# A change to a kernel

A Trainium2 kernel in raw Bass. Each change is traced through the code before it is run; then its result is given, and at the end why.

## The inputs

From the reference program:

~~~python
kernel_name = 'mk_decoder_preln_d1_seqx_r8_14fb7f'
~~~

The reference program's inputs, by name, type and shape:

~~~text
x: float32 [8, 128, 256]
ctx_2048: float32 [8, 128, 256]
mask_Bx1x2048_fk1: float32 [8, 1, 256]
L0_attn_w_qkv: float32 [768, 256]
L0_attn_w_out: float32 [256, 256]
L0_attn_w_c1: float32 [64, 256]
L0_attn_w_c2: float32 [1, 64]
L0_xattn_Wq: float32 [128, 128]
L0_xattn_bq: float32 [128]
L0_xattn_Wk: float32 [128, 128]
L0_xattn_bk: float32 [128]
L0_xattn_Wv: float32 [128, 128]
L0_xattn_bv: float32 [128]
L0_ffn_expert_bias: float32 [8]
L0_ffn_gate_w: float32 [8, 256]
L0_ffn_w1: float32 [8, 128, 256]
L0_ffn_w2: float32 [8, 256, 128]
L0_ffn_w3: float32 [8, 128, 256]
L0_ffn_sw1: float32 [128, 256]
L0_ffn_sw2: float32 [256, 128]
L0_ffn_sw3: float32 [128, 256]
~~~

## The kernel

This version passes the check below. Parts that the changes do not touch are left out, as marked.

~~~python
from contextlib import ExitStack
import concourse.bass as bass
from concourse import mybir
import numpy as np
F32 = mybir.dt.float32
BF16 = mybir.dt.bfloat16
ALU = mybir.AluOpType
ACT = mybir.ActivationFunctionType
AX = mybir.AxisListType
P = 128
B, D = 8, 256
PAIRS = B // 2
H = 16
HD1, HD2 = D // H, P // H
E = 8
# ... lines 16 to 26 left out
HALF, U = P // 2, H // 2
# ... lines 28 to 31 left out
UP0, UP1, MISC, DOWN = 4, 5, 6, 7
PV, SEL = UP0, UP1
KEY_BANK, VALUE_BANK = 2, 3
BOTH, FIRST, SECOND = slice(0, 2), slice(0, 1), slice(1, 2)
TURN0, TURN1 = PAIRS - 1, PAIRS
def columns(batches):
    return slice(P * batches.start, P * batches.stop)
class Banks:
    def __init__(self, turn, up, logits, gates, down):
# ... lines 41 to 47 stand in the diff
        return Banks(MISC, (MISC, SEL), MISC, DOWN, DOWN)
    return Banks(UP0, (UP0, UP1), UP0, DOWN, DOWN)
PAIR_BANKS = (0, 2, MISC)
SELF_BANKS = (DOWN, MISC)
# ... lines 52 to 58 stand in the diff
def wait(engine, sem, count):
    if count > 0:
        engine.wait_ge(sem, count)
def out_bank(j):
    return MISC if j else 1
def query_bank(c):
    return MISC if c else KEY_BANK
def place_bank(i, a):
    return (0, 2)[a] if i == PAIRS - 1 else SEL
# ... lines 68 to 82 left out
def decoder(nc, x, ctx_in, mask, wqkv, wout, wq, wk, wv, bq, bk, bv, ebias, gate, w13, w2,
            cos, sin, keep_qk, keep_kq, ident, lower, out):
    with ExitStack() as stack:
# ... lines 86 to 89 left out
        ps = stack.enter_context(nc.psum_tensor("ps", [P, 8, 512], F32))
# ... lines 91 to 102 left out
        id_f = sb("id_f", [P, P])
# ... lines 104 to 136 left out
        stack2 = [[sb(f"stack2_{p}{n}", [P, U, 2, D], BF16) for n in "qk"] for p in range(2)]
# ... lines 138 to 155 left out
        gates = sb("gates", [P, 2, E])
        gT = sb("gT", [E, D])
        g_bc = sb("g_bc", [P, E, D])
# ... lines 159 to 245 left out
        exp2 = sem("exp2")
# ... lines 247 to 249 left out
        x2_chain = sem("x2_chain")
# ... lines 251 to 258 left out
        gates_ready = sem("gates_ready")
        g_ps = sem("g_ps")
        gT_sb = sem("gT_sb")
        spread_ps = sem("spread_ps")
        spread_sb = sem("spread_sb")
# ... lines 264 to 266 left out
        u_ready = sem("u_ready")
# ... lines 268 to 274 left out
        def x2_read(turn):
            return 3 * turn + 2
# ... lines 277 to 285 left out
        def _(sp):
# ... lines 287 to 290 left out
            def load_masks(i):
                sp.dma_start(m_bc[:, i % 3], mask[2 * i:2 * i + 2].rearrange("a o t -> o a t").broadcast_to([P, 2, D])
# ... lines 293 to 314 left out
            def cross_mask_rows(i):
                for n in range(2):
                    for s in range(2):
                        rows = d_mrow[n, i, s].rearrange("j d a t -> (j d) (a t)").rearrange("r (o n) -> r o n", o=1)
                        sp.dma_start(stack2[i % 2][n][MASK_SLOTS[s]::STEP2].rearrange("r u a t -> r u (a t)"),
                                     rows.broadcast_to([2 * HD2, U, 2 * D])).then_inc(mask2_ld[i % 2], 16)
            def cross_max(i, a):
                sp.wait_ge(mT2_sb, 2 * i + a + 1)
                for half in range(2):
                    first = HALF * half + MAX_ROW2
                    sp.dma_start(stack2[i % 2][0][first:first + 2 * STEP2 + 1:STEP2, :, a, :],
                                 mT2[HALF * half:HALF * half + 3 * U, a, :]).then_inc(mrow2_ld[a], 16)
# ... lines 327 to 332 left out
            def gates_store(turn, batches=BOTH):
                cols = columns(batches)
                sp.wait_ge(gT_sb, turn + 1)
                sp.dma_start(d_gates[:, cols], gT[:, cols]).then_inc(g_st, 16)
            def gates_load(turn, batches=BOTH):
                cols = columns(batches)
                sp.wait_ge(g_st, 16 * (turn + 1))
                for q in range(E // 2):
                    rows = d_gates[2 * q:2 * q + 2, cols].rearrange("(o e) t -> o e t", o=1)
                    sp.dma_start(g_bc[:, 2 * q:2 * q + 2, cols],
                                 rows.broadcast_to([P, 2, cols.stop - cols.start])).then_inc(g_ld[q], 16)
# ... lines 344 to 351 left out
            def body(i, has_experts, has_self, has_next):
# ... lines 353 to 355 left out
                if has_experts:
                    gates_store(f)
                if has_next:
                    self_part(s, 1)
                if has_experts:
                    gates_load(f)
                if has_next:
                    self_part(s, 2)
                cross_max(i, 0)
# ... lines 365 to 382 left out
                cross_max(i, 1)
# ... lines 384 to 386 left out
            sp.dma_start(id_f[:], ident).then_inc(ld_ident, 16)
# ... lines 388 to 416 left out
            for i in range(1, PAIRS - 2):
                body(i, True, True, True)
            body(PAIRS - 2, True, True, False)
            cross_max(PAIRS - 1, 0)
            gates_store(PAIRS - 2)
# ... lines 422 to 429 stand in the diff
        @block.tensor
        def _(pe):
            def self_turn(j):
                pe.wait_ge(xn1_ready, j + 1)
                wait(pe, rope_read, 2 * min(j, 2))
                wait(pe, o2_sb, 2 * (j - 2))
                for k in range(KT):
                    for a in range(2):
                        mm = pe.transpose(ps[:, UP0, D * k + P * a:D * k + P * (a + 1)],
                                          xn1[:, a, P * k:P * (k + 1)], id_f[:])
                mm.then_inc(xT1_ps, 1)
            def self_project(j, n):
# ... lines 442 to 444 left out
                elif n == 1:
                    pe.wait_ge(v1_ready, j + 1)
                elif j == 1:
                    pe.wait_ge(rope_read, 1)
                elif j == 2:
                    pe.wait_ge(attn_ready, 1)
                else:
                    pe.wait_ge(x2_chain, x2_read(2 * (j - 3) + 1))
# ... lines 453 to 467 left out
            def self_max_scores(j, c):
# ... lines 469 to 473 left out
                elif c == 1:
                    if j == 0:
                        pe.wait_ge(v1_ready, 1)
                    elif j == 1:
# ... lines 478 to 497 left out
            def self_exp_scores(j, c, banks):
# ... lines 499 to 502 left out
                elif c >= len(banks):
# ... lines 504 to 513 left out
            def self_values(j, c):
# ... lines 515 to 520 left out
                for n in range(4):
                    mm = pe.matmul(ps[32 * n:32 * n + 32, DOWN, P * g:P * (g + 1)], v1[:, j % 2, a, 4 * g + n, :],
                                   prob1[:, c % 2, P * n:P * (n + 1)], start=True, stop=True)
                mm.then_inc(values1, 1)
            def self_place(j, a):
# ... lines 526 to 528 left out
                elif j == 0:
                    pe.wait_ge(rope_read, 3)
                elif j + 1 < PAIRS:
                    pe.wait_ge(rope_read, 2 * j + 3)
                else:
                    pe.wait_ge(x2_chain, x2_read(2 * (j - 2) + 1))
                for q in range(2):
                    for parity in range(2):
                        mm = pe.matmul(ps[HALF * parity:HALF * (parity + 1), (SEL, MISC)[a], D * q:D * (q + 1)],
# ... lines 538 to 566 left out
            def cross_max_scores(i, a, u, pair):
# ... lines 568 to 583 left out
                if i == PAIRS - 1:
                    if a == 0 and u == 0:
                        pe.wait_ge(mT2_sb, 2 * i)
                    elif a == 0 and u > 5:
                        pe.wait_ge(exp2, 16 * i + u - 7)
                    else:
                        pe.wait_ge(max2_done, 16 * i + U * a + u)
                elif a == 0 and u < 2:
                    wait(pe, exp2, 16 * i - 1 + u if i else 0)
                elif a == 0 or u < 5:
                    pe.wait_ge(max2_done, 16 * i + U * a + u - 1 + (a and u == 4))
                if a == 1 and u > 4 and i < PAIRS - 1:
                    pe.wait_ge(exp2, 16 * i + u - 4)
# ... lines 597 to 603 left out
            def cross_turn_max(i, a):
                pe.wait_ge(mparts2_ready, 2 * i + a + 1)
                mT = ps[:, turn_bank(i, a), :].bitcast(BF16)
                for t in range(2):
                    mm = pe.transpose(mT[:, P * t:P * (t + 1)], mparts2[:, a, t], id_b[:])
                mm.then_inc(mT2_ps, 1)
            def cross_exp_scores(i, a, u, pair):
                p = i % 2
                if u == 0:
                    pe.wait_ge(mrow2_ld[a], 32 * (i + 1))
                if i == PAIRS - 1:
                    if a == 0 and u == 0:
                        pe.wait_ge(mT2_sb, 2 * i + 1)
                    elif a == 0:
# ... lines 618 to 628 stand in the diff
                    pe.wait_ge(max2_done, 16 * i + 11)
                elif u < 5 and u != 1:
                    pe.wait_ge(max2_done, 16 * i + (13, 14, 16)[u - 2])
                elif u > 4:
                    pe.wait_ge(exp2, 16 * i + u - 1)
                for t in range(2):
                    for half in range(2):
                        rows = slice(HALF * half, HALF * (half + 1))
                        mm = pe.matmul(ps[:, PAIR_BANKS[pair] + half, D * t:D * (t + 1)],
                                       stack2[p][1][rows, u, a, P * t:P * (t + 1)],
                                       stack2[p][0][rows, u, a, :], start=True, stop=True)
                mm.then_inc(scores_b2, 1)
            def cross_values(i, a, g, t):
                if t == 0:
                    pe.wait_ge(exp2, 16 * i + U * a + 2 * g + 2)
                    if g == 0:
                        pe.wait_ge(v2_ready, i + 1)
                        if a == 1:
                            pe.wait_ge(o2_sb, 2 * i + 1)
                        elif i == 0:
                            pe.wait_ge(rope_read, 6)
                        elif i < PAIRS - 1:
                            pe.wait_ge(u_ready, 9 * i)
                        else:
                            pe.wait_ge(o2_sb, 2 * i)
                windows = v2[:, 2 * a + t].rearrange("p h c -> p (h c)")
                for n in range(4):
                    h = 4 * g + n
                    first = 32 * h - HD2 * (g % 2)
                    mm = pe.matmul(ps[32 * n:32 * n + 32, PV, D * (g // 2):D * (g // 2 + 1)],
                                   windows[:, first:first + 32], prob[:, h % 8, D * t:D * (t + 1)],
                                   start=(g % 2 == 0 and t == 0), stop=(g % 2 == 1 and t == 1), skip_group_check=True)
                if t == 1:
                    mm.then_inc(values2, 1)
            def cross_place(i, a):
                pe.wait_ge(o2_sb, 2 * i + a + 1)
                if a == 1 and i < PAIRS - 1:
                    pe.wait_ge(x2_chain, x2_read(2 * i))
                elif a == 1:
                    pe.wait_ge(exp2, 16 * PAIRS)
                elif i == PAIRS - 1:
                    pe.wait_ge(exp2, 16 * i + U)
                elif i == 0:
                    pe.wait_ge(attn_ready, 3)
                else:
                    pe.wait_ge(u_ready, 9 * i)
                for q in range(2):
                    for g in range(2):
                        mm = pe.matmul(ps[HALF * g:HALF * (g + 1), place_bank(i, a), D * q:D * (q + 1)],
                                       own2[:, q], o2[:, g, :], start=True, stop=True)
                mm.then_inc(placed2, 1)
            def experts_turn(i, batches=BOTH):
                bank, rows = banks_of(i, batches), range(batches.start, batches.stop)
                if batches == BOTH:
                    if i + 3 < PAIRS:
                        pe.wait_ge(rope_read, 2 * (i + 4))
                    elif i + 2 < PAIRS:
# ... lines 686 to 688 left out
                elif batches == FIRST:
                    pe.wait_ge(exp2, 16 * (PAIRS - 1) + U)
                else:
                    pe.wait_ge(exp2, 16 * PAIRS)
                pe.wait_ge(xn3_ready, i + 1)
                for k in range(KT):
                    for a in rows:
                        mm = pe.transpose(ps[:, bank.turn, D * k + P * a:D * k + P * (a + 1)],
                                          xn3[:, a, P * k:P * (k + 1)], id_f[:])
                mm.then_inc(xT3_ps, 1)
            def experts_score(i, batches=BOTH):
# ... lines 700 to 708 left out
            def expert_up(i, n, batches=BOTH):
                e, u, cols = ORDER[n], 9 * i + n, columns(batches)
                if n > 1:
                    pe.wait_ge(u_ready, u - 1)
                if u == 0:
                    pe.wait_ge(ld_experts, 16 * 6)
                if n == 0:
                    pe.wait_ge(ez_ready, i + 1)
                    wait(pe, u_ready, 9 * i)
                if n == 1 and batches == BOTH:
                    if i + 2 < PAIRS:
# ... lines 720 to 727 stand in the diff
                    for k in range(KT):
                        mm = pe.matmul(ps[:, banks_of(i, batches).up[n % 2], D * w + cols.start:D * w + cols.stop],
                                       w13_sb[:, e, k, w, :], xn3T[:, k, cols], start=(k == 0), stop=(k == KT - 1))
                mm.then_inc(up, 1)
            def experts_gates(i, batches=BOTH):
                pe.wait_ge(gates_ready, i + 1)
# ... lines 734 to 753 stand in the diff
                    mm = pe.matmul(ps[:, banks_of(i, batches).down, D * a:D * (a + 1)], hT[:, n % 2, P * a:P * (a + 1)],
                                   w2_sb[:, e, :], start=(n == 0 and a == batches.start), stop=(n == E),
                                   skip_group_check=True)
                mm.then_inc(down, 1)
            def body(i, has_experts, has_self, has_next):
                j, s, f = i + 1, i + 2, i - 1
                order = LEAD if i else LATE
                for step in range(9):
                    if step == 0:
                        for u in order[0]:
                            cross_max_scores(i, 0, u, u % 2)
# ... lines 765 to 768 left out
                    if has_experts and step == 0:
                        cross_place(f, 1)
                    if has_self and step > 0:
                        self_values(j, step - 1)
                    if step > 0:
                        for u in order[step]:
                            cross_max_scores(i, 0, u, u % 2)
# ... lines 776 to 789 left out
                if has_experts:
                    expert_up(f, 0)
                    experts_gates(f)
                    expert_up(f, 1)
                for k in range(E + 2):
                    if has_experts and k + 2 <= E:
                        expert_up(f, k + 2)
                    if k == 0:
                        cross_turn_max(i, 0)
# ... lines 799 to 805 left out
                    if 3 < k < 8:
                        cross_max_scores(i, 1, k - 4, k % 2)
                    if has_experts and k > 0:
                        expert_down(f, k - 1)
                for n, (kind, u, pair) in enumerate(JOBS):
                    if (kind, u) == ("exp", 1):
# ... lines 812 to 815 left out
                    if kind == "exp":
                        cross_exp_scores(i, 0, u, pair)
                        if u >= 2:
                            cross_values(i, 0, (u - 2) // 2, u % 2)
                    else:
                        cross_max_scores(i, 1, u, pair)
                    if (kind, u) == ("exp", 5):
                        cross_turn_max(i, 1)
                for t in range(2):
                    cross_values(i, 0, 3, t)
                for u in range(U + 2):
                    if u < U:
                        cross_exp_scores(i, 1, u, u % 2)
                    if has_next and u < 8:
                        self_max_scores(s, u)
                    if u >= 2:
                        cross_values(i, 1, (u - 2) // 2, u % 2)
                    if u == 2:
                        cross_place(i, 0)
                    if has_self and not has_next:
                        for n in EARLY[u]:
                            cross_max_scores(j, 0, n, 2)
# ... lines 838 to 875 left out
            cross_place(last - 1, 1)
            cross_max_scores(last, 0, 6, 0)
            cross_max_scores(last, 0, 7, 1)
            experts_turn(last - 1)
            experts_score(last - 1)
            cross_turn_max(last, 0)
            cross_max_scores(last, 1, 0, 1)
            expert_up(last - 1, 0)
            experts_gates(last - 1)
            expert_up(last - 1, 1)
# ... lines 886 to 917 stand in the diff
                if k == 0:
                    cross_place(last, 1)
                if k > 0:
                    expert_down(TURN0, k - 1, FIRST)
                if k == 4:
                    experts_turn(TURN1, SECOND)
                if k == 5:
                    experts_score(TURN1, SECOND)
# ... lines 926 to 932 stand in the diff
                if k > 0:
                    expert_down(TURN1, k - 1, SECOND)
        @block.scalar
        def _(act):
            def self_tokens(j):
                act.wait_ge(xT1_ps, j + 1)
                wait(act, up, 9 * (j - 3))
                act.copy(xn1T[:].rearrange("p k s -> p (k s)"), ps[:, UP0, :]).then_inc(xT1_sb, 1)
            def self_values_copy(j):
# ... lines 942 to 945 left out
                act.copy(v1[:, j % 2, :, :, 0:HD1], ps[:, UP0 if j else MISC, :].rearrange("p (a h d) -> p a h d", a=2, h=H)
                         ).then_inc(v1_ready, 1)
            def self_high(j):
                act.wait_ge(rope_done, 2 * j + 2)
                wait(act, stack1_ld, N_STACK1 * j)
                act.copy(parts1[:, 0], qk1[:]).then_inc(high1, 1)
            def self_mid(j):
                act.wait_ge(rest1_ready, j + 1)
                act.copy(parts1[:, 1], qk1[:]).then_inc(mid1, 1)
            def self_turn_max(j):
                act.wait_ge(mT1_ps, j + 1)
                act.copy(mT1[:], ps[0:3 * H, MISC, :].bitcast(BF16)[:, 0:D]).then_inc(mT1_sb, 1)
# ... lines 958 to 962 left out
            def self_out(j, a):
                act.wait_ge(values1, 8 * j + 4 * a + 4)
                wait(act, placed1, 2 * (j - 1) + a + 1)
                act.copy(o1[:, :, P * a:P * (a + 1)], ps[:, DOWN, :].rearrange("p (g s) -> p g s", g=4)
                         ).then_inc(o1_sb, 1)
            def turn_max(i, a):
                act.wait_ge(mT2_ps, 2 * i + a + 1)
                wait(act, mrow2_ld[a], 32 * i)
                act.copy(mT2[:, a, :], ps[:, turn_bank(i, a), :].bitcast(BF16)[:, 0:D]).then_inc(mT2_sb, 1)
            def exponential(i, a, u, pair):
                n = U * a + u
                act.wait_ge(scores_b2, 16 * i + n + 1)
                if n % 2 == 0:
                    wait(act, values2, 8 * i + n // 2 - 1)
                bank = PAIR_BANKS[pair]
                act.activation(prob[:, 2 * (u % 4):2 * (u % 4) + 2, :], ps[:, bank:bank + 2, :], ACT.Exp).then_inc(exp2, 1)
            def cross_out(i, a):
                act.wait_ge(values2, 8 * i + 4 * a + 4)
                wait(act, placed2, 2 * i + a)
                act.copy(o2[:].rearrange("p g s -> p (g s)"), ps[:, PV, :]).then_inc(o2_sb, 1)
            def cross_high(c, n):
# ... lines 984 to 988 left out
                act.copy(parts2[:, 0], qk2[:]).then_inc(high2[n], 1)
            def cross_mid(c, n):
                act.wait_ge(rest2_ready[n], c + 1)
                act.copy(parts2[:, 1], qk2[:]).then_inc(mid2[n], 1)
            def experts_tokens(i, batches=BOTH):
                cols = columns(batches)
                act.wait_ge(xT3_ps, i + 1)
                act.copy(xn3T[:, :, cols],
                         ps[:, banks_of(i, batches).turn, :].rearrange("p (k s) -> p k s", k=KT)[:, :, cols]
                         ).then_inc(xT3_sb, 1)
            def experts_logits(i, batches=BOTH):
                act.wait_ge(logits, i + 1)
                act.activation(ez[:, batches, :].rearrange("p a e -> p (a e)"),
                               ps[:, banks_of(i, batches).logits, E * batches.start:E * batches.stop], ACT.Exp, scale=-1.0
                               ).then_inc(ez_ready, 1)
            def tanh_up(i, n, batches=BOTH):
                cols = columns(batches)
# ... lines 1006 to 1011 stand in the diff
                act.copy(gT[:, cols], ps[0:E, banks_of(i, batches).gates, D + cols.start:D + cols.stop]).then_inc(gT_sb, 1)
            def body(i, has_experts, has_self, has_next):
                j, s, f = i + 1, i + 2, i - 1
                if has_experts:
                    cross_out(f, 1)
# ... lines 1017 to 1025 left out
                if has_experts:
                    experts_tokens(f)
# ... lines 1028 to 1031 left out
                if has_experts:
                    experts_logits(f)
                if has_next:
                    self_mid(s)
                if has_experts:
                    experts_gates(f)
                for k in range(E + 1):
                    if has_experts:
                        tanh_up(f, k)
                    if k == 0:
                        turn_max(i, 0)
# ... lines 1043 to 1050 left out
                for kind, u, pair in JOBS:
                    if kind == "exp":
                        exponential(i, 0, u, pair)
                    if (kind, u) == ("exp", 5):
                        turn_max(i, 1)
                cross_out(i, 0)
                for u in range(U):
                    exponential(i, 1, u, u % 2)
# ... lines 1059 to 1072 left out
            act.dma_start(bv_sb[:], bv.broadcast_to([P, P])).then_inc(ld_cross, 16)
# ... lines 1074 to 1076 left out
            act.dma_start(ebias_sb[:], ebias.broadcast_to([P, E])).then_inc(ld_gate, 16)
            act.dma_start(gate_sb[:], gate.rearrange("(k p) n -> p k n", p=P)).then_inc(ld_gate, 16)
            act.dma_start(lower_sb[:].rearrange("p e f -> p (e f)"), lower.broadcast_to([P, E * E])).then_inc(ld_gate, 16)
# ... lines 1080 to 1098 left out
            last = PAIRS - 1
            cross_out(last - 1, 1)
            experts_tokens(last - 1)
            experts_logits(last - 1)
            turn_max(last, 0)
# ... lines 1104 to 1121 stand in the diff
                    cross_out(last, 1)
# ... lines 1123 to 1132 stand in the diff
        def _(pool):
            nc.gpsimd.memset(minus_half[:], -0.5).then_inc(small_fills, 1)
            def inverse_deviation(which, turn):
                pool.wait_ge(var_ready[which], turn + 1)
                nc.gpsimd.tensor_tensor(rstd[:], var_eps[:], minus_half[:], ALU.pow).then_inc(rstd_ready[which], 1)
            def self_sine(j):
                for n in range(2):
                    pool.wait_ge(rope_read, 2 * j + n + 1)
                    part = swapped[:, n, :].rearrange("p (g s) -> p g s", g=4)
                    nc.gpsimd.tensor_tensor(part, part, sin_sb[:].rearrange("p (o s) -> p o s", o=1)
                                            .broadcast_to([P, 4, P]), ALU.mult).then_inc(sin_done, 1)
            def cross_mask_values(c):
                pool.wait_ge(v2t_ready, c + 1)
                wait(pool, values2, 8 * c)
                for n in range(4):
                    keep = m_col[:, c % 3, n // 2, n % 2:n % 2 + 1].rearrange("p (o u) -> p o u", o=1)
                    ins = nc.gpsimd.tensor_tensor(v2[:, n, :, 0:HD2], v2t[:, n, :].rearrange("p (h d) -> p h d", h=H),
                                                  keep.broadcast_to([P, H, HD2]), ALU.mult)
# ... lines 1151 to 1156 left out
            def expert_product(i, n, batches=BOTH):
                u, cols = 9 * i + n, columns(batches)
                pool.wait_ge(u_ready, u + 1)
# ... lines 1160 to 1218 left out
            nc.gpsimd.tensor_copy(own1[:].rearrange("p q (n d) -> p q n d", n=4),
                                  id_f[:].rearrange("p (n q d) -> p q n d", n=4, q=2)).then_inc(owns, 1)
            for q in range(2):
                nc.gpsimd.tensor_copy(own2[:, q].rearrange("p (j n d) -> p j n d", j=2, n=4),
                                      id_f[:].rearrange("p (n q j d) -> p q j n d", n=4, q=2, j=2)[:, q]).then_inc(owns, 1)
# ... lines 1224 to 1237 left out
            body(0, False, True, True)
            for i in range(1, PAIRS - 2):
                body(i, True, True, True)
            body(PAIRS - 2, True, True, False)
            cross_mask_values(PAIRS - 1)
# ... lines 1243 to 1249 stand in the diff
                if n == 3:
                    inverse_deviation(2, TURN1)
            for n in range(E + 1):
                expert_product(TURN1, n, SECOND)
        @block.vector
        def _(dve):
            v = nc.vector
            ln = [Chain(dve, s, 2) for s in (ln1_chain, ln2_chain, ln3_chain)]
            def layer_norm(which, turn, src, xn, ready, batches=BOTH):
# ... lines 1259 to 1275 left out
            def mask_rows():
# ... lines 1277 to 1295 left out
                for c in range(3):
                    src = mrow_q[:, c:c + 1, :]
                    ins = v.tensor_copy(mrow_k[:, 3 + 3 * c:6 + 3 * c, :], src.broadcast_to([B, 3, D]))
# ... lines 1299 to 1315 left out
            def self_rope(j, n):
                dve.wait_ge(proj1, 2 * j + n + 1)
                v.tensor_tensor(qk1[:, n, :].rearrange("p (g s) -> p g s", g=4),
                                ps[:, (UP1, UP0)[n], :].rearrange("p (g s) -> p g s", g=4),
                                cos_sb[:].rearrange("p (o s) -> p o s", o=1).broadcast_to([P, 4, P]), ALU.mult)
                v.stream_shuffle(swapped[:, n, :], ps[:, (UP1, UP0)[n], :], [lane ^ U for lane in range(32)]
# ... lines 1322 to 1337 left out
            def self_normalise(j, a):
                cols = slice(P * a, P * (a + 1))
                own = ps[:, (SEL, MISC)[a], :].rearrange("p (q c s) -> p q c s", q=2, c=KT)
# ... lines 1341 to 1350 left out
            x2c = Chain(dve, x2_chain, 3)
# ... lines 1352 to 1372 left out
            def cross_value_bias(c):
                dve.wait_ge(v2_proj, c + 1)
                wait(dve, v2_ready, c)
                v.tensor_tensor(v2t[:], ps[:, VALUE_BANK, :].rearrange("p (n c) -> p n c", n=4),
                                bv_sb[:].rearrange("p (o c) -> p o c", o=1).broadcast_to([P, 4, P]), ALU.add
                                ).then_inc(v2t_ready, 1)
            def cross_max(i, a, u, pair):
                bank = PAIR_BANKS[pair]
                dve.wait_ge(scores_a2, 16 * i + U * a + u + 1)
                v.tensor_reduce(max2[:, a].rearrange("p t (j u) -> p j t u", j=2)[:, :, :, u],
                                ps[:, bank:bank + 2, :].rearrange("p j (t s) -> p j t s", t=2), AX.X, ALU.max
                                ).then_inc(max2_done, 1)
            def cross_max_parts(i, a):
                dve.wait_ge(max2_done, 16 * i + U * (a + 1))
                if i == 0 and a == 0:
                    dve.wait_ge(fills2, 3)
                parts = mparts2[:, a].rearrange("p t (j r) -> p (t j) r", j=2)
                max_parts(mp2, 2 * i + a, max2[:, a].rearrange("p t (j u) -> p (t j) u", j=2),
                          mrest2[:, a].rearrange("p t (j u) -> p (t j) u", j=2),
                          [parts[:, :, U * c:U * (c + 1)] for c in range(3)], mparts2_ready)
# ... lines 1393 to 1403 left out
            def experts_norm(i, batches=BOTH):
                p = (PAIRS - 1 if batches == SECOND else i) % 3
                dve.wait_ge(x2_ready, 2 * PAIRS if batches == SECOND else 2 * i + batches.stop)
                if batches == BOTH:
                    dve.wait_ge(xT1_ps, min(i + 4, PAIRS))
                layer_norm(2, i, xr[:, p], xn3, xn3_ready, batches)
            def read_up(i, n, batches=BOTH):
                cols = columns(batches)
                dve.wait_ge(up, 9 * i + n + 1)
                wait(dve, th_ready, 9 * i + max(n - 1, 0))
                wait(dve, wu_ready, 9 * i + max(n - 1, 0))
                src = ps[:, banks_of(i, batches).up[n % 2], :].rearrange("p (w t) -> p w t", w=2)[:, :, cols]
# ... lines 1416 to 1423 stand in the diff
                    ins = v.tensor_tensor(u13[:, n % 2, :, cols], src,
                                          gate_row.broadcast_to([P, 2, cols.stop - cols.start]), ALU.mult)
                ins.then_inc(u_ready, 1)
            def hidden(i, n, batches=BOTH):
                cols = columns(batches)
# ... lines 1429 to 1433 left out
            def experts_route(i, batches=BOTH):
                b, nb = batches, batches.stop - batches.start
                dve.wait_ge(ez_ready, i + 1)
                if i == 0:
                    dve.wait_ge(ld_gate, 16 * 3)
                route.start(i)
                route.link(v.tensor_scalar(den[:, b], ez[:, b], 1.0, None, ALU.add))
                route.link(v.reciprocal(score[:, b], den[:, b]))
                route.link(v.tensor_tensor(biased[:, b], score[:, b],
                                           ebias_sb[:].rearrange("p (o e) -> p o e", o=1).broadcast_to([P, nb, E]),
                                           ALU.add))
                other = biased[:, b].rearrange("p a (o f) -> p a o f", o=1).broadcast_to([P, nb, E, E])
                own = biased[:, b].rearrange("p a (e o) -> p a e o", o=1).broadcast_to([P, nb, E, E])
                v.tensor_tensor(above[:, b], other, own, ALU.is_gt)
                route.link(v.tensor_tensor(equal[:, b], other, own, ALU.is_equal))
                route.link(v.tensor_tensor(equal[:, b], equal[:, b],
                                           lower_sb[:].rearrange("p (o e) f -> p o e f", o=1)
                                           .broadcast_to([P, nb, E, E]), ALU.mult))
                route.link(v.tensor_tensor(above[:, b], above[:, b], equal[:, b], ALU.add))
                route.link(v.tensor_reduce(rank[:, b], above[:, b], AX.X, ALU.add))
                v.scalar_tensor_tensor(gates[:, b], rank[:, b], 2.0, score[:, b], ALU.is_lt, ALU.mult
                                       ).then_inc(gates_ready, 1)
                route.end()
            def experts_finish(i, batches=BOTH):
                p = (PAIRS - 1 if batches == SECOND else i) % 3
                dve.wait_ge(down, 9 * (i + 1))
                v.scalar_tensor_tensor(xr[:, p, batches], ps[:, banks_of(i, batches).down, :]
                                       .rearrange("p (a d) -> p a d", a=2)[:, batches], 0.5,
                                       xr[:, p, batches], ALU.mult, ALU.add).then_inc(x3_ready, 1)
            def body(i, has_experts, has_self, has_next):
# ... lines 1464 to 1467 left out
                for u in range(2):
                    cross_max(i, 0, u, u % 2)
                if has_experts:
                    cross_out(f, 1)
                    experts_norm(f)
                for u in range(2, 6):
                    cross_max(i, 0, u, u % 2)
# ... lines 1475 to 1481 left out
                cross_max(i, 0, 6, 0)
                if has_experts:
                    experts_route(f)
                cross_max(i, 0, 7, 1)
                cross_max_parts(i, 0)
                if has_experts:
                    read_up(f, 0)
                if has_self:
                    self_normalise(j, 1)
                for k in range(E + 1):
                    if has_experts and k < E:
                        read_up(f, k + 1)
# ... lines 1494 to 1504 left out
                    if 3 < k < 8:
                        cross_max(i, 1, k - 4, k % 2)
                if has_experts:
                    experts_finish(f)
                for kind, u, pair in JOBS:
                    if kind == "max":
                        cross_max(i, 1, u, pair)
                cross_max_parts(i, 1)
# ... lines 1513 to 1518 left out
                if has_self and not has_next:
                    for u in range(4):
                        cross_max(j, 0, u, 2)
                cross_out(i, 0)
                if has_self and not has_next:
                    for u in range(4, 6):
                        cross_max(j, 0, u, 2)
# ... lines 1526 to 1529 left out
            v.tensor_copy(id_b[:], id_f[:]).then_inc(consts, 1)
            v.tensor_copy(keep_sb[:], keep_f[:].rearrange("p n (o s) -> p n o s", o=1).broadcast_to([P, 2, 4, P])
# ... lines 1532 to 1565 left out
            cross_out(last - 1, 1)
            experts_norm(last - 1)
            for u in (6, 7):
                cross_max(last, 0, u, u - 6)
            cross_max_parts(last, 0)
            experts_route(last - 1)
# ... lines 1572 to 1589 stand in the diff
                    if k < E:
                        read_up(turn, k + 1, batches)
                    hidden(turn, k, batches)
                    if k == 0 and batches == FIRST:
                        cross_out(PAIRS - 1, 1)
                    if k == 2 and batches == FIRST:
                        experts_norm(TURN1, SECOND)
                    if k == 7 and batches == FIRST:
                        experts_route(TURN1, SECOND)
                experts_finish(turn, batches)
def _tables():
# ... lines 1601 to 1603 left out
    cos = np.repeat(np.tile(np.cos(angle), (2, 1)), U, axis=0).astype(np.float32)
    sin = np.repeat(np.tile(np.sin(angle), (2, 1)) * sign, U, axis=0).astype(np.float32)
# ... lines 1606 to 1608 left out
    return cos, sin, keep, np.ascontiguousarray(keep.T), np.eye(P, dtype=np.float32), lower
def kernel(**inputs):
# ... lines 1611 to 1613 left out
    parity, depth, low = np.arange(2)[:, None, None], np.arange(HD1)[None, :, None], np.arange(U)[None, None, :]
# ... lines 1615 to 1617 left out
    half, pair = np.arange(2)[:, None, None], np.arange(U)[None, None, :]
# ... lines 1619 to 1634 left out
    for name, a in arrays.items():
        a = np.ascontiguousarray(a)
        feed[f"in_{name}"] = a
        args.append(nc.dram_tensor(f"in_{name}", a.shape, mybir.dt.from_np(a.dtype), kind="ExternalInput").ap())
    args.append(nc.dram_tensor("out_0", (B, P, D), F32, kind="ExternalOutput").ap())
# ... lines 1640 to 1642 left out
~~~

## The check

Each version is built for the chip and then run in the instruction-level simulator with its race detector on. The run must end, and the outputs must be finite and agree with the reference within bounds. A version can fail by a data race, a semaphore race, a deadlock, NaN or inf, wrong values, a read of memory that it has not written, or a refusal by the build. The simulator fills memory that was never written with NaN and refuses most reads of bytes that still belong to an earlier tile.

## Change 1, to the kernel above

~~~diff
--- before.py
+++ after.py
@@ -41,7 +41,7 @@
         self.turn, self.up, self.logits, self.gates, self.down = turn, up, logits, gates, down
 def banks_of(i, batches):
     if batches == FIRST:
-        return Banks(1, (SEL, 0), 1, 1, 1)
+        return Banks(1, (0, SEL), 1, None, 1)
     if batches == SECOND:
         return Banks(3, (3, MISC), 3, None, PV)
     if i == PAIRS - 2:
@@ -52,7 +52,14 @@
 JOBS = (("exp", 0, 0), ("max", 4, 1), ("exp", 1, 2), ("max", 5, 0), ("exp", 2, 1), ("max", 6, 2), ("exp", 3, 0),
         ("max", 7, 1), ("exp", 4, 1), ("exp", 5, 0), ("exp", 6, 1), ("exp", 7, 0))
 EARLY = ((0,), (1,), (2,), (3,), (), (), (), (4,), (5,), ())
-SPREAD = (DOWN, 2)
+LAST_JOBS = ((("exp", 0), ("max", 1), ("exp", 1), ("max", 2), ("exp", 2), ("max", 3)),
+             (("values", 0), ("exp", 3), ("max", 4)),
+             (("exp", 4), ("values", 1), ("max", 5)),
+             (("exp", 5), ("max", 6)),
+             (("values", 2), ("exp", 6), ("max", 7)),
+             (("exp", 7),), (("values", 3),), (), (), ())
+SPREAD = ((SEL, 1), (DOWN, 2))
+LAST_PAIR = (1, 1, 1, 2, 1, 2, 1, 2)
 LEAD = ((0, 1), (2,), (3,), (), (4,), (5,), (6,), (), (7,))
 LATE = ((), (), (), (0, 1), (), (2, 3), (4,), (5,), (6, 7))
 ORDER = (E,) + tuple(range(E))
@@ -422,8 +429,6 @@
             gates_load(PAIRS - 2)
             cross_max(PAIRS - 1, 1)
             store(PAIRS - 2)
-            gates_store(TURN0, FIRST)
-            gates_load(TURN0, FIRST)
             store_batch(TURN0, 0)
             store_batch(TURN1, 1)
             sp.wait_ge(out_st, 16 * (PAIRS + 1))
@@ -618,11 +623,11 @@
                         pe.wait_ge(exp2, 16 * i + u)
                     elif u == 0:
                         pe.wait_ge(mT2_sb, 2 * i + 2)
-                    elif u == 1:
+                    elif u == 3:
                         pe.wait_ge(x3_ready, i)
                         pe.wait_ge(u_ready, 9 * i)
                     else:
-                        pe.wait_ge(exp2, 16 * i + U + u - 1)
+                        pe.wait_ge(exp2, 16 * i + U + u - (u > 3))
                 elif a == 1:
                     pe.wait_ge(exp2, 16 * i + U + max(u - 1, 0))
                 elif u == 0:
@@ -720,8 +725,10 @@
                         pe.wait_ge(attn_ready, 2 * (i + 2) + 1)
                     else:
                         pe.wait_ge(x2_chain, x2_read(2 * i + 1))
+                if n == 0 and batches == FIRST:
+                    pe.wait_ge(x2_chain, x2_read(2 * TURN0))
                 if n == 1 and batches == FIRST:
-                    pe.wait_ge(x2_chain, x2_read(2 * TURN0))
+                    pe.wait_ge(spread_sb, 1)
                 if n == 1 and batches == SECOND:
                     pe.wait_ge(exp2, 16 * PAIRS)
                 for w in range(2):
@@ -734,20 +741,25 @@
                 for a in range(batches.start, batches.stop):
                     mm = pe.transpose(ps[0:E, banks_of(i, batches).gates, D + P * a:D + P * (a + 1)], gates[:, a, :], id_f[:])
                 mm.then_inc(g_ps, 1)
-            def gates_spread():
-                pe.wait_ge(gates_ready, TURN1 + 1)
-                pe.wait_ge(x2_chain, x2_read(2 * TURN0 + 1))
-                pe.wait_ge(exp2, 16 * PAIRS)
+            def gates_spread(i, a):
+                pe.wait_ge(gates_ready, i + 1)
+                if a == 0:
+                    pe.wait_ge(u_ready, 9 * TURN0)
+                else:
+                    pe.wait_ge(x2_chain, x2_read(2 * TURN0 + 1))
+                    pe.wait_ge(exp2, 16 * PAIRS)
                 for e in range(E):
-                    mm = pe.matmul(ps[:, SPREAD[e // 4], P * (e % 4):P * (e % 4 + 1)],
-                                   gates[:, 1, e:e + 1].broadcast_to([P, P]), id_f[:], start=True, stop=True)
+                    mm = pe.matmul(ps[:, SPREAD[a][e // 4], P * (e % 4):P * (e % 4 + 1)],
+                                   gates[:, a, e:e + 1].broadcast_to([P, P]), id_f[:], start=True, stop=True)
                     if e % 4 == 3:
                         mm.then_inc(spread_ps, 1)
             def expert_down(i, n, batches=BOTH):
                 e = ORDER[n]
                 pe.wait_ge(h_ready, 9 * i + n + 1)
-                if n == 0 and batches != SECOND:
+                if n == 0 and batches == BOTH:
                     pe.wait_ge(gT_sb, i + 1)
+                if n == 0 and batches == FIRST:
+                    pe.wait_ge(spread_sb, 2)
                 if n == 0 and batches == SECOND:
                     pe.wait_ge(o2_sb, 2 * PAIRS)
                 for a in range(batches.start, batches.stop):
@@ -886,32 +898,34 @@
             for k in range(E + 2):
                 if k + 2 <= E:
                     expert_up(last - 1, k + 2)
-                if k < 4:
-                    for u in (2 * k, 2 * k + 1):
+                for kind, u in LAST_JOBS[k]:
+                    if kind == "exp":
                         cross_exp_scores(last, 0, u, 0)
-                if 0 < k < 5:
-                    for t in range(2):
-                        cross_values(last, 0, k - 1, t)
-                if k < 7:
-                    cross_max_scores(last, 1, k + 1, 1)
-                if k == 5:
-                    cross_place(last, 0)
+                    elif kind == "max":
+                        cross_max_scores(last, 1, u, 1)
+                    else:
+                        for t in range(2):
+                            cross_values(last, 0, u, t)
                 if k > 0:
                     expert_down(last - 1, k - 1)
+                if k == 5:
+                    cross_turn_max(last, 1)
                 if k == 7:
+                    cross_place(last, 0)
+                if k > 6:
+                    cross_exp_scores(last, 1, k - 7, LAST_PAIR[k - 7])
+            for u in range(3, U + 2):
+                if u < U:
+                    cross_exp_scores(last, 1, u, LAST_PAIR[u])
+                for n in ((0, 1) if u == 3 else (u - 2,)):
+                    cross_values(last, 1, n // 2, n % 2)
+                if u == 4:
                     experts_turn(TURN0, FIRST)
-                if k == 8:
+                if u == 6:
                     experts_score(TURN0, FIRST)
-                    cross_turn_max(last, 1)
-            for u in range(U + 2):
-                if u < U:
-                    cross_exp_scores(last, 1, u, 2 if u % 2 else 1)
-                if u >= 2:
-                    cross_values(last, 1, (u - 2) // 2, u % 2)
-                if u == 3:
-                    experts_gates(TURN0, FIRST)
-                if u > 7:
-                    expert_up(TURN0, u - 8, FIRST)
+            expert_up(TURN0, 0, FIRST)
+            gates_spread(TURN0, 0)
+            expert_up(TURN0, 1, FIRST)
             for k in range(E + 2):
                 if k + 2 <= E:
                     expert_up(TURN0, k + 2, FIRST)
@@ -926,7 +940,7 @@
             for n in range(2):
                 expert_up(TURN1, n, SECOND)
                 if n == 0:
-                    gates_spread()
+                    gates_spread(TURN1, 1)
             for k in range(E + 2):
                 if k + 2 <= E:
                     expert_up(TURN1, k + 2, SECOND)
@@ -1006,6 +1020,11 @@
                 act.wait_ge(u_ready, 9 * i + n + 1)
                 wait(act, h_ready, 9 * i + max(n - 1, 0))
                 act.activation(tanh_u[:, n % 2, cols], u13[:, n % 2, 0, cols], ACT.Tanh, scale=0.5).then_inc(th_ready, 1)
+            def spread(a):
+                for q in range(2):
+                    act.wait_ge(spread_ps, 2 * a + q + 1)
+                    act.copy(g_bc[:, 4 * q:4 * q + 4, P * a:P * (a + 1)],
+                             ps[:, SPREAD[a][q], :].rearrange("p (e s) -> p e s", e=4)).then_inc(spread_sb, 1)
             def experts_gates(i, batches=BOTH):
                 cols = columns(batches)
                 act.wait_ge(g_ps, i + 1)
@@ -1104,18 +1123,21 @@
             experts_gates(last - 1)
             for k in range(E + 1):
                 tanh_up(last - 1, k)
-                if k < 4:
-                    for u in (2 * k, 2 * k + 1):
+                for kind, u in LAST_JOBS[k]:
+                    if kind == "exp":
                         exponential(last, 0, u, 0)
-                if k == 4:
+                if k == 6:
                     cross_out(last, 0)
-            experts_tokens(TURN0, FIRST)
-            experts_logits(TURN0, FIRST)
-            turn_max(last, 1)
-            for u in range(U):
-                exponential(last, 1, u, 2 if u % 2 else 1)
-                if u == 2:
-                    experts_gates(TURN0, FIRST)
+                    turn_max(last, 1)
+                if k > 6:
+                    exponential(last, 1, k - 7, LAST_PAIR[k - 7])
+            for u in range(2, U):
+                exponential(last, 1, u, LAST_PAIR[u])
+                if u == 4:
+                    experts_tokens(TURN0, FIRST)
+                if u == 6:
+                    experts_logits(TURN0, FIRST)
+            spread(0)
             for n in range(E + 1):
                 tanh_up(TURN0, n, FIRST)
                 if n == 0:
@@ -1123,10 +1145,7 @@
                 if n == 5:
                     experts_tokens(TURN1, SECOND)
                     experts_logits(TURN1, SECOND)
-            for q in range(2):
-                act.wait_ge(spread_ps, q + 1)
-                act.copy(g_bc[:, 4 * q:4 * q + 4, P:2 * P], ps[:, SPREAD[q], :].rearrange("p (e s) -> p e s", e=4)
-                         ).then_inc(spread_sb, 1)
+            spread(1)
             for n in range(E + 1):
                 tanh_up(TURN1, n, SECOND)
         @block.gpsimd
@@ -1243,7 +1262,7 @@
             inverse_deviation(2, PAIRS - 2)
             for n in range(E + 1):
                 expert_product(PAIRS - 2, n)
-                if n == 7:
+                if n == E:
                     inverse_deviation(2, TURN0)
             for n in range(E + 1):
                 expert_product(TURN0, n, FIRST)
@@ -1416,8 +1435,8 @@
                 if ORDER[n] == E:
                     ins = v.tensor_copy(u13[:, n % 2, :, cols], src)
                 else:
-                    if batches == SECOND:
-                        dve.wait_ge(spread_sb, ORDER[n] // 4 + 1)
+                    if batches != BOTH:
+                        dve.wait_ge(spread_sb, 2 * batches.start + ORDER[n] // 4 + 1)
                     else:
                         dve.wait_ge(g_ld[ORDER[n] // 2], 16 * (i + 1))
                     gate_row = g_bc[:, ORDER[n]:ORDER[n] + 1, cols]
@@ -1572,18 +1591,21 @@
             cross_max(last, 1, 0, 1)
             read_up(last - 1, 0)
             for k in range(E + 1):
-                if k < E:
+                if 0 < k < E:
+                    read_up(last - 1, k + 1)
+                for kind, u in LAST_JOBS[k]:
+                    if kind == "max":
+                        cross_max(last, 1, u, 1)
+                if k == 0:
                     read_up(last - 1, k + 1)
                 hidden(last - 1, k)
-                if k < 7:
-                    cross_max(last, 1, k + 1, 1)
-                if k == 5:
+                if k == 4:
+                    cross_max_parts(last, 1)
+                if k == 7:
                     cross_out(last, 0)
-                if k == 6:
-                    cross_max_parts(last, 1)
-                    experts_norm(TURN0, FIRST)
+            experts_finish(last - 1)
+            experts_norm(TURN0, FIRST)
             experts_route(TURN0, FIRST)
-            experts_finish(last - 1)
             for turn, batches in ((TURN0, FIRST), (TURN1, SECOND)):
                 read_up(turn, 0, batches)
                 for k in range(E + 1):
~~~

### Trace

**1. Diff inventory.**
- `banks_of` FIRST: up (5,0) becomes (0,5); gates None; turn, logits and down stay in bank 1.
- New tables `LAST_JOBS` (10 rows), `SPREAD=((5,1),(7,2))`, `LAST_PAIR`.
- SP: the TURN0 gates store and load go.
- PE `cross_exp_scores`: new waits for last, a=1.
- `expert_up` FIRST: n=0 waits on `x2_chain`, n=1 on `spread_sb` 1.
- `gates_spread(i,a)` serves both batches; `expert_down` FIRST waits `spread_sb` 2.
- PE tail reordered; ACT tail reordered, with `spread(a)`.
- Pool: inverse deviation moves from n=7 to n=8.
- DVE: `read_up` waits on `spread_sb`; tail reordered; `experts_finish(2)` now precedes norm and route.

**2. First trips: can the engines block each other?** PE k=0: up(2,2) needs `u_ready` 19, from read_up(2,0). Then exp0, max1, exp1 (`exp2` 49), max2, exp2, max3. ACT issues tanh(2,0) (u_ready 19), then exponentials 0, 1, 2. DVE issues cross_max 1, 2, 3, then read_up(2,1), whose up(2,1) was issued before the loop. PE k=1: up(2,3) needs u_ready 20, supplied by read_up(2,1). Values 0 needs exp2 50, met by ACT k=0. Max4 needs max2_done 60 = 48+8+4, DVE k=0. No cycle.

**3. Middle trip, k=4.** PE: up(2,6) needs u_ready 23 (read_up(2,4), DVE k=3). Values 2 needs exp2 54 (exponential 5, ACT k=3); max7 needs 63 (DVE k=3). ACT exponential 6 needs values2 24+3-1=26, g1, issued at PE k=2. DVE reads max7 and then runs `cross_max_parts`. PE k=5 can then pass `mparts2_ready` 8.

**4. End of that loop.** PE k=6: values 3 needs exp2 56, after exp7 at k=5. ACT k=6 `cross_out(last,0)` needs values2 28, then turn_max needs mT2_ps 8 (PE k=5). PE k=7: place needs o2_sb 7 and exp2 56; exp(1,0) needs mT2_sb 8 and mrow2_ld[1] 128. SP reaches `cross_max(3,1)` without any removed step. DVE k=7 cross_out needs the placement issued before exp(1,0). PE k=8 and k=9 need exp2 57 and 58; ACT supplies them at k=7 and k=8. down(2,8) needs h_ready 27 from DVE k=8, whose tanh is the first ACT item of k=8.

**5. Is the turn bank for (3,1) free at k=5?** `cross_turn_max` now runs between up(2,6) in bank 6, whose read is DVE k=5, and up(2,8). `turn_bank` is left out. If it were bank 6, `mparts2_ready` 8 would not cover read_up(2,6). If it is in pair 1 (2 or 3), that semaphore proves all max readers done and exp(1,0) waits `mT2_sb` 8. For (3,0), bank 6 would be hit by up(2,0) with no mT2_sb wait, so at least that bank is not 6. The value for (3,1) is not printed; it stays a residual risk.

**6. Pair reuse in a=1.** Pairs are 1,1,1,2,1,2,1,2. u=1: exp2 57, u=2: 58. u=3 enters banks 6 and 7 with `x3_ready` 3 (bank 7 read by finish(2)) and `u_ready` 27 (bank 6 read). Since finish(2) now precedes norm and needs only down 27, it is reachable. u=4 waits 59, meaning exponentials through u=2, the pair's last user. u=5: 60, through u=3. u=6: 61; u=7: 62. Every reuse is covered by `U + u - (u > 3)`.

**7. `prob` slots.** n=8 waits values2 27 (slot 0 last read by g2 of a=0); n=10 waits 28; n=12 waits 29, g0 of a=1, at PE u=3; n=14 waits 30, closed by g1 t=1 at PE u=5. PE values g1 needs exp2 60, which is exponential 3. PV's new a=1 group waits o2_sb 7.

**8. TURN0 turn and logits in bank 1.** PE u=4 waits exp2 56, so pair 0 is read, and xn3_ready 4. DVE norm follows finish(2); Pool runs inverse deviation after product(2,8), whose u_ready 27 is DVE k=7. ACT tokens come after exponential 4, when the turn is issuable. Score at PE u=6 follows values g2 t=0, needing exp2 62 (exponential 5), which ACT reaches after tokens. The score's own lines are left out.

**9. Spread for batch 0: who last read banks 5 and 1?** Bank 5: read_up(2,7), closed by `pe.wait_ge(u_ready, 9 * TURN0)` = 27. Bank 1: ACT logits; `gates_ready` 4 follows `ez_ready` 4. up(3,1) reuses bank 5 after `spread_sb` 1; down(3,0) reuses bank 1 after `spread_sb` 2. up(3,0) writes bank 0 after `x2_read(6)`=20, cross_out(last,0)'s read.

**10. `g_bc` overwritten by ACT.** Columns 0:128 were filled by DMA for turn 2 and read through read_up(2,8). DVE waited all four `g_ld`; u_ready 27 reaches PE before spread_ps, then ACT. The old DMA is therefore complete. `gates[:,0]` is overwritten only after logits 4, issued behind the turn-2 gate transposes, and the Trainium skill's tensor engine page says MATMULs complete in program order.

**11. Spread counts.** spread_ps 1,2 then 3,4. `read_up` waits 0+1, 0+2 for FIRST, 2+1, 2+2 for SECOND. n=0 is expert E and needs no gate. g_ps and gT_sb now end at 3, and nobody waits for 4.

**12. Handoff to TURN0's experts.** ACT: spread(0), tanh(3,0), cross_out(last,1). PE: up(3,0), spread, up(3,1), up(3,2) with u_ready 28, place(last,1) with o2_sb 8 and exp2 64. DVE reads up 0 and 1, hidden 0, then cross_out(3,1). No cycle. hT slot 0 is safe, since finish(2) waited down 27.

**13. Batch 1.** Spread uses banks 7 and 2: exp2 64 frees 7, `x2_read(7)` frees 2. Turn in bank 3 waits exp2 64; up in bank 6 waits 64; down in 4 waits o2_sb 8. Accumulation groups in banks 1, 4 and 7 have no foreign start inside them on the printed lines.

**14. Weighing.** No printed line yields a fault. The riskiest new access is the spread into banks 5 and 1, closed by `u_ready` 27 and `gates_ready` 4, with `spread_sb` guarding reuse. The unprinted `turn_bank(3,1)` is what remains; were it bank 6, a race would come first. The forecast is a pass.

Verdict before the run: it passes the check (chance of passing: 82 in 100).

### Result

The version passed the check.

## Why change 1 passed

A near version deadlocked:

~~~text
DeadlockException: Deadlock detected!
simulate(): machine quiescent with 22 timeline(s) still parked — deadlock:
  Core 0: DVE waits for PL, PL waits for DVE.
  Core 0: DVE is stuck at I-4424 (EventSemaphore, just before kernel.py:1451): wu_ready (Sem220) is 26 and must be >= 27. PL I-3399 (TensorTensor, kernel.py:1180) would add 1, but comes 2 instructions after I-3396, where PL is stuck; 18 more instructions would add to it.
  Core 0: PL is stuck at I-3396 (TensorTensor, kernel.py:1156): var_ready2 (Sem125) is 3 and must be >= 4. DVE I-4474 (TensorScalarPtr, kernel.py:1287) would add 1, but comes 28 instructions after I-4424, where DVE is stuck.
[cut]
~~~

From that version to this one:

~~~diff
--- before.py
+++ after.py
@@ -1263,5 +1263,5 @@
             for n in range(E + 1):
                 expert_product(PAIRS - 2, n)
-                if n == 7:
+                if n == E:
                     inverse_deviation(2, TURN0)
             for n in range(E + 1):
@@ -1605,4 +1605,6 @@
                     cross_out(last, 0)
             experts_finish(last - 1)
+            experts_norm(TURN0, FIRST)
+            experts_route(TURN0, FIRST)
             for turn, batches in ((TURN0, FIRST), (TURN1, SECOND)):
                 read_up(turn, 0, batches)
~~~

The place most easily broken is the handover between DVE and Pool at the end of turn 2. DVE's last `hidden(last - 1, k)`, k=8, needs `wu_ready` 27, which comes from Pool's `expert_product(PAIRS - 2, 8)`. The layer norm of TURN0 stands after that on DVE, behind `experts_finish(last - 1)`. Pool's `inverse_deviation(2, TURN0)` waits for `var_ready` 4, a product of that norm. `if n == E:` puts the wait behind the last product, so Pool supplies 27 first.

The near version had `if n == 7:`. Its message shows the cycle: DVE stuck with `wu_ready` at 26, needing 27, and Pool stuck with `var_ready2` at 3, needing 4, before its last product. In-order engine queues decide it; the code gives the order and the message confirms it.

The near version also lacked `experts_norm(TURN0, FIRST)` and `experts_route(TURN0, FIRST)` at the place shown. The adder named, I-4474, is then likely the TURN1 norm. By the code both edits are needed: with the norm present, n == 7 still waits on something behind `hidden(2,8)`; with only n == E, PE's `experts_turn(TURN0, FIRST)` would lack `xn3_ready` 4. Neither half was run alone (not run).

On a chip. No chip run of this version is shown, and a pass in the simulator leaves that open.

The trace in hindsight. The forecast was right. Step 8 decided it: "DVE norm follows finish(2); Pool runs inverse deviation after product(2,8)". It did not spell out the `wu_ready` 27 dependency of `hidden(2,8)` that makes this order necessary.

Recounted: `x2_read(6)` is 20, the a=1 waits run 57, 58, 59, 60, 61, 62 around the separate u=3 wait, and `values2` runs 27 to 30.

Step 5 rested on `turn_bank`, left out, and named the gap; the pass settles that doubt for the simulator only. Step 8 left the score's unseen lines open, and these too ran clean there.

To carry over. When a layer norm moves past another turn's last `hidden` on DVE, check that Pool's matching `inverse_deviation` wait also moves behind the last product that this `hidden` needs. Check too that the norm is still issued once for each turn that waits on it.
